# A change to a kernel

A Trainium2 kernel in raw Bass. Each change is traced through the code before it is run; then its result is given, and at the end why.

## The inputs

From the reference program:

~~~python
kernel_name = 'mk_gnn_ffn_d2_gnn_r16_4999b5'
~~~

The reference program's inputs, by name, type and shape:

~~~text
x: float32 [3125, 256]
src: int32 [100000]
dst: int32 [100000]
edge_attr_128: float32 [100000, 128]
L0_gnn_Wn: float32 [256, 256]
L0_gnn_bn: float32 [256]
L0_gnn_We: float32 [256, 128]
L0_gnn_be: float32 [256]
L0_gnn_attn: float32 [1, 1, 256]
L0_ffn_Wr: float32 [256, 8]
L0_ffn_W1s: float32 [256, 1024]
L0_ffn_b1s: float32 [1024]
L0_ffn_W2s: float32 [1024, 256]
L0_ffn_b2s: float32 [256]
L0_ffn_W1p: float32 [8, 256, 1024]
L0_ffn_b1p: float32 [8, 1024]
L0_ffn_W2p: float32 [8, 1024, 256]
L0_ffn_b2p: float32 [8, 256]
L1_gnn_W1: float32 [256, 1024]
L1_gnn_att_src1: float32 [4, 256]
L1_gnn_att_dst1: float32 [4, 256]
L1_gnn_b1: float32 [1024]
L1_gnn_gn_w: float32 [1024]
L1_gnn_gn_b: float32 [1024]
L1_gnn_gn_ms: float32 [1024]
L1_gnn_W2: float32 [1024, 256]
L1_gnn_att_src2: float32 [1, 256]
L1_gnn_att_dst2: float32 [1, 256]
L1_gnn_b2: float32 [256]
L1_ffn_router_w: float32 [8, 256]
L1_ffn_w1: float32 [8, 256, 256]
L1_ffn_b1: float32 [8, 256]
L1_ffn_w2: float32 [8, 256, 256]
L1_ffn_b2: float32 [8, 256]
~~~

## The kernel

This version passes the check below. Parts that the changes do not touch are left out, as marked.

~~~python
from contextlib import ExitStack
import concourse.bass as bass
from concourse import mybir
F32 = mybir.dt.float32
BF16 = mybir.dt.bfloat16
F16 = mybir.dt.float16
I32 = mybir.dt.int32
ALU = mybir.AluOpType
ACT = mybir.ActivationFunctionType
AX_X = mybir.AxisListType.X
P = 128
BIG = 1.0e30
# ... lines 13 to 15 left out
NT = -(-N_NODES // P)
# ... lines 17 to 20 left out
EW = EC * P
ER = -(-N_EDGES // EW)
# ... lines 23 to 41 left out
    def sb(self, name, shape, dt=F32):
        return self.ctx.enter_context(self.nc.sbuf_tensor(f"{self.tag}_{name}", shape, dt))
    def ps(self, name, shape, dt=F32):
# ... lines 45 to 51 left out
def wait_alone(eng, sem, value):
    eng.wait_ge(sem, value)
    eng.nop(nofuse=True)
# ... lines 55 to 84 left out
def project_nodes(nc, sems, tag, X, ident, weights, width, finish, xT_all=None):
    with ExitStack() as ctx:
# ... lines 87 to 122 left out
        def _(pool):
            pool.wait_ge(s_rstd, 1)
            with strides(pool, NT, UNROLL) as i:
                for u in range(UNROLL):
                    wait_alone(pool, finished, i + (u + 1))
                    nc.gpsimd.tensor_tensor(xn[:, u, :], X[:, at(i + u), :].rearrange("p o d -> p (o d)"),
                                            mv[:, at(i + u), 0].to_broadcast([P, D]), ALU.subtract).then_inc(centred, 1)
                    wait_alone(pool, centred, i + (u + 1))
                    nc.gpsimd.tensor_tensor(xn[:, u, :], xn[:, u, :], rstd[:, at(i + u)].to_broadcast([P, D]),
                                            ALU.mult).then_inc(xn_ready, 1)
# ... lines 133 to 173 left out
def edge_constants(nc, sems, g, src, dst, dpad, srclo):
    with ExitStack() as ctx:
# ... lines 176 to 236 left out
        def _(dve):
# ... lines 238 to 262 left out
            for out, other in ((g.start_bias, prev), (g.end_bias, nxt)):
                link(nc.vector.tensor_tensor(out[:, :], dst_f[:, :], other[:, :], ALU.not_equal))
                link(nc.vector.tensor_scalar(out[:, :], out[:, :], -BIG, None, ALU.mult))
        turns = [(g.hi, hi_f), (g.lo, lo_f), (g.key, key_f)]
        @block.tensor
        def _(pe):
            pe.wait_ge(ready, 1)
            for n, (_, row) in enumerate(turns):
# ... lines 271 to 279 left out
        def _(act):
            for n, (lane, _) in enumerate(turns):
                for t in range(EC):
                    m = n * EC + t
                    act.wait_ge(turned_ready, m + 1)
                    nc.scalar.activation(lane[:, t:CH:EC], turned[m % 2][:, 0:ER], ACT.Copy).then_inc(copied, 1)
def gnn0_project(nc, sems, g, X, a):
    with ExitStack() as ctx:
# ... lines 288 to 297 left out
        with ExitStack() as inner:
# ... lines 299 to 313 left out
            def _(dve):
                dve.wait_ge(loaded, 96)
                nc.vector.tensor_tensor(bias[:, :], bn[:, :], be[:, :], ALU.add)
                for c in range(KD):
                    nc.vector.tensor_scalar(attn_wide[:, c, :], g.ones[:, :], attn[:, c:c + 1], None,
                                            ALU.mult).then_inc(bias_ready, 1)
# ... lines 320 to 352 left out
def edge_softmax(nc, sems, g, a):
# ... lines 354 to 358 left out
    with ExitStack() as ctx:
# ... lines 360 to 385 left out
        top = k.sb("top", [ER, EW])
# ... lines 387 to 392 left out
        part = [k.sb(f"part{n}", [ER, EW]) for n in range(3)]
        block = ctx.enter_context(nc.Block())
        @block.sync
        def _(sp):
            with strides(sp, rounds, 2) as r:
                for u in range(2):
                    sp.wait_ge(scaled_ready, r + (u + 1))
                    rows = attr[bass.ds((r + u) * (AT_ONCE * P), AT_ONCE * P), :].rearrange("(c p) d -> p c d", p=P)
                    for half in (slice(0, P // 2), slice(P // 2, P)):
                        sp.dma_start(raw[half, u, :, :], rows[half, :, :]).then_inc(attr_in[u], 16)
# ... lines 403 to 408 left out
        def _(pool):
            pool.sem_inc(scaled_ready, 2)
            def scale(u, n):
                return nc.gpsimd.tensor_tensor(scaled[:, u, :, :], raw[:, u, :, :],
                                               g.v[:, :].rearrange("p (o d) -> p o d", o=1).to_broadcast([P, n, P]),
                                               ALU.mult)
# ... lines 415 to 426 left out
        def _(act):
# ... lines 428 to 433 left out
            for t in range(EC):
                act.wait_ge(turned_ready, t + 1)
                nc.scalar.activation(score_r[:, t * P:(t + 1) * P], turned[t % 2][0:ER, 0:P], ACT.Copy).then_inc(copied, 1)
            act.wait_ge(diff_ready, 1)
            nc.scalar.activation(prob[:, :], top[:, :], ACT.Exp).then_inc(prob_ready, 1)
            for n in range(3):
                for t in range(EC):
                    m = (n + 1) * EC + t
                    act.wait_ge(turned_ready, m + 1)
                    nc.scalar.activation(g.PT[:, t:CH:EC, n], turned[m % 2][:, 0:ER], ACT.Copy).then_inc(copied, 1)
        @block.tensor
        def _(pe):
# ... lines 446 to 469 left out
            for n in range(3):
                pe.wait_ge(split_ready, n + 1)
                for t in range(EC):
                    m = (n + 1) * EC + t
                    pe.wait_ge(copied, m - 1)
                    nc.tensor.transpose(turned[m % 2][:, 0:ER], part[n][:, t * P:(t + 1) * P],
                                        g.ident[0:ER, 0:ER]).then_inc(turned_ready, 1)
        @block.vector
        def _(dve):
            link = linked(dve, step)
            link(nc.vector.tensor_copy(parts[:, 0, :], g.HS[:, :]))
            link(nc.vector.tensor_tensor(left[:, :], g.HS[:, :], parts[:, 0, :], ALU.subtract))
            link(nc.vector.tensor_copy(parts[:, 1, :], left[:, :]))
            link(nc.vector.tensor_tensor(left[:, :], left[:, :], parts[:, 1, :], ALU.subtract))
# ... lines 484 to 492 left out
            def select(r, u):
                chunks = bass.ds((r + u) * LOOK, LOOK)
                nc.vector.tensor_tensor(pick_hi[:, u, :, :],
                                        g.hi[:, chunks].rearrange("p (c o) -> p c o", o=1).to_broadcast([P, LOOK, NT]),
                                        g.iota_hi[:, :].rearrange("p (o h) -> p o h", o=1).to_broadcast([P, LOOK, NT]),
# ... lines 498 to 500 left out
                nc.vector.tensor_tensor(picked[:, u, :, :], pick_hi[:, u, :, :],
                                        sums[u][:, 0:LOOK * NT].rearrange("p (c h) -> p c h", h=NT),
                                        ALU.mult).then_inc(sel_step, 1)
# ... lines 504 to 524 left out
            nc.vector.scalar_tensor_tensor(out=score[:, :], in0=ea[:, :], scalar=0.01, in1=ea[:, :],
                                           op0=ALU.mult, op1=ALU.max).then_inc(score_ready, 1)
# ... lines 527 to 542 left out
            link(nc.vector.tensor_tensor_scan(top[:, ::-1], g.end_bias[:, ::-1], run[:, ::-1], -BIG, ALU.add, ALU.max))
            carry_over(1, g.end_bias, top, 0,
                       lambda: nc.vector.tensor_tensor_scan(carry[:, 0:ER][:, ::-1], lines[:, 0:ER][:, ::-1],
                                                            lines[:, ER:2 * ER][:, ::-1], -BIG, ALU.add, ALU.max))
            link(nc.vector.tensor_tensor_scan(top[:, ::-1], g.end_bias[:, ::-1], run[:, ::-1], carry_in[:, 0:1],
                                              ALU.add, ALU.max))
            nc.vector.tensor_tensor(top[:, :], score_r[:, :], top[:, :], ALU.subtract).then_inc(diff_ready, 1)
            dve.wait_ge(prob_ready, 1)
            for n in range(3):
                link(nc.vector.tensor_copy(part_h[:, :], prob[:, :]))
                nc.vector.tensor_copy(part[n][:, :], part_h[:, :]).then_inc(split_ready, 1)
                link(nc.vector.tensor_tensor(prob[:, :], prob[:, :], part_h[:, :], ALU.subtract))
RING = 16
WEIGHTED_BY_DVE = 0
def edge_matrices(nc, sems, g, X):
    with ExitStack() as ctx:
# ... lines 559 to 591 left out
        def _(dve):
            link = linked(dve, step)
            nc.vector.memset(zeros[:, :], 0.0).then_inc(zeroed, 1)
            def hot(b, c, item):
# ... lines 596 to 599 left out
                for n in range(WEIGHTED_BY_DVE):
                    nc.vector.tensor_scalar(lane[:, at(slot), n + 1, :], g.iota_lo[:, :], g.lo[:, at(c)],
                                            g.PT[:, at(c), n], ALU.is_equal, ALU.mult)
# ... lines 603 to 608 left out
            for t in range(NT):
                nc.vector.tensor_scalar(new[:, t % 2, :], agg[:, t + 1, 0:D], rden[:, t:t + 1], 0.0,
                                        ALU.mult, ALU.max).then_inc(new_step, 1)
# ... lines 612 to 614 left out
        def _(pool):
# ... lines 616 to 618 left out
            def weigh(b, c, item):
                slot = item % RING
                wait_alone(pool, hot_ready, item + 1)
                nc.gpsimd.tensor_tensor(lane[:, at(slot), 4 - n:4, :].rearrange("p o n l -> p (o n) l"),
                                        lane[:, at(slot), 0, :].to_broadcast([P, n, P]),
                                        g.PT[:, at(c), 3 - n:3].rearrange("p o n -> p (o n)").rearrange(
                                            "p (n o) -> p n o", o=1).to_broadcast([P, n, P]),
                                        ALU.mult).then_inc(weighted_ready, 1)
# ... lines 627 to 667 left out
        def _(act):
            act.sem_inc(drained, 2)
            act.sem_inc(agg_kept, 1)
            def keep(i):
                nc.scalar.activation(agg[:, at(i), :], abank[0][:, 0:D + 1], ACT.Copy).then_inc(agg_kept, 1)
            with act.Fori(0, NT) as i:
                act.wait_ge(stored, i * 16 + 16)
                for s in range(SUB):
# ... lines 676 to 680 left out
                    nc.scalar.activation(counts[:, at(i % 2), :].rearrange("p o (h d) -> p (o h) d", d=P)[:, :, mine],
                                         cbank[s % 2][:, 0:JW].rearrange("p (h j) -> p h j", j=DB),
                                         ACT.Copy).then_inc(counts_ready, 1)
                    nc.scalar.activation(AT[:, :, mine], wbank[s % 2][:, 0:JW].rearrange("p (h j) -> p h j", j=DB),
                                         ACT.Copy).then_inc(drained, 1)
# ... lines 686 to 688 left out
        def _(sp):
            sp.wait_ge(AT_clear, 2)
            for q in range(0, SLOT_TILES, GROUP):
                sp.dma_start(g.slot_rows[q * P:(q + GROUP) * P, :].rearrange("(t p) d -> p t d", p=P),
                             no_rows[:, :].rearrange("p (o d) -> p o d", o=1).to_broadcast([P, GROUP, D])
# ... lines 694 to 702 left out
H1 = 4
SLOPE1 = 0.2
def gnn1_tables(nc, sems, g, X, a):
    with ExitStack() as ctx:
        k = Names(nc, ctx, sems, "tab1")
        wa = k.sb("wa", [P, KD, 2 * H1])
        with ExitStack() as inner:
# ... lines 710 to 717 left out
            def _(sp):
                sp.dma_start(g.W1[:, :, :], a["L1_gnn_W1"].rearrange("(k p) n -> p k n", p=P)).then_inc(loaded, 16)
                for n, name in enumerate(("L1_gnn_att_src1", "L1_gnn_att_dst1")):
# ... lines 721 to 724 left out
            def _(dve):
                link = linked(dve, step)
                dve.wait_ge(loaded, 64)
                for n in range(2):
                    for c in range(KD):
                        link(nc.vector.tensor_tensor(prod[:, :, :], att[n][:, :, :],
                                                     g.W1[:, c, :].rearrange("p (h c) -> p h c", h=H1), ALU.mult))
# ... lines 732 to 742 left out
        def finish(i, psum, xn):
            nc.vector.tensor_copy(g.XN[:, at(i), 0:D], xn)
            return nc.vector.tensor_copy(g.AL[:, at(i), :], psum[:, 0:2 * H1])
        project_nodes(nc, sems, "ln1", X, g.ident, lambda c: wa[:, c, :], 2 * H1, finish)
    rows_of(nc, sems, "rows1", g, g.AL, 2 * H1, g.al_rows)
def rows_of(nc, sems, tag, g, table, n, dram):
    with ExitStack() as ctx:
# ... lines 750 to 761 left out
        def _(act):
            for j in range(n):
                act.wait_ge(turned_ready, j + 1)
                nc.scalar.activation(row[:, j, :], turned[j % 2][:, 0:P], ACT.Copy).then_inc(copied, 1)
        @block.sync
        def _(sp):
            for j in range(n):
                sp.wait_ge(copied, j + 1)
                sp.dma_start(dram[j].rearrange("(t p) -> t p", p=P), row[:, j, :]).then_inc(stored, 16)
# ... lines 771 to 776 stand in the diff
        C = k.sb("C", [P, 2, NT * P])
        ar = k.sb("ar", [P, 2, H1, P])
        work = [k.sb(f"work{b}", [P, NT * P]) for b in range(2)]
        A = [k.sb(f"A{b}", [P, NT, P]) for b in range(2)]
# ... lines 781 to 786 stand in the diff
        aggT = [k.sb(f"aggT{b}", [P, D]) for b in range(2)]
        h1t = k.sb("h1t", [P, H1 * KD, P])
        absT = k.ps("absT", [P, 4096], BF16)
# ... lines 790 to 798 stand in the diff
        def tiles(eng, body):
            body(0, first=True)
            body(1)
            with eng.Fori(2, NT - 1) as i:
                body(i)
# ... lines 804 to 809 stand in the diff
                         every_lane(g.al_rows[0:H1, :].rearrange("h n -> (h n)"), H1 * NT * P)).then_inc(rows_in, 16)
            def load(i):
                sp.dma_start(C[:, parity(i), :].rearrange("p o n -> p (o n)"),
                             g.ct[at(i), :, :].rearrange("o p n -> p (o n)")).then_inc(c_in, 16)
                sp.dma_start(ar[:, parity(i), :, :].rearrange("p o h d -> p (o h) d"),
                             g.al_rows[H1:2 * H1, bass.ds(i * P, P)].rearrange("(o h) d -> o h d", o=1)
                             .to_broadcast([P, H1, P])).then_inc(c_in, 16)
# ... lines 817 to 823 stand in the diff
                    store(i - 1)
            def store(i):
                sp.wait_ge(o_ready, i * UN + UN)
                sp.dma_start(g.h1[at(i), :, :].rearrange("o p n -> p (o n)"),
                             h1t[:, :, :].rearrange("p j d -> p (j d)")).then_inc(stored, 16)
            load(0)
            tiles(sp, body)
            store(NT - 1)
            sp.wait_ge(stored, NT * 16)
        @block.gpsimd
        def _(pool):
            def body(i, first=False, last=False):
# ... lines 836 to 848 stand in the diff
            def scale_sums(i, h, early):
                act.wait_ge(rd_ready, i * UN + h + 1)
                if not early:
                    act.wait_ge(turned_ready, i * UN + h - 1)
                nc.scalar.activation(aggn[h % 2][:, :], agg[h % 2][:, 0:D], ACT.Copy,
                                     scale=rd[:, h % 2:h % 2 + 1]).then_inc(s_ready, 1)
            def copy_turned(i, h, early):
                act.wait_ge(turned_ready, i * UN + h + 1)
                if not early:
                    act.wait_ge(out_ready, i * UN + h)
                nc.scalar.activation(aggT[h % 2][:, :], fin[:, 0:D], ACT.Copy).then_inc(t_ready, 1)
            def keep_out(i, h, first_tile):
                act.wait_ge(out_ready, i * UN + h + 1)
                if h == 0 and not first_tile:
                    act.wait_ge(stored, i * 16)
                for c in range(KD):
                    j = h * KD + c
                    last = nc.scalar.activation(h1t[:, j, :], fin[:, D + c * P:D + (c + 1) * P], ACT.Identity,
                                                bias=g.b1c[:, j:j + 1])
                last.then_inc(o_ready, 1)
            def absents(i, first=False):
                wait_alone(act, loops_in, i + 1)
                if not first:
# ... lines 872 to 877 stand in the diff
                for by, do in ((2, scale_sums), (3, copy_turned), (4, keep_out)):
                    ti, th = back(i, h, by)
                    if (first and h < by) or (over and h - by >= H1):
                        continue
                    start = isinstance(ti, int) and ti == 0
# ... lines 883 to 894 stand in the diff
        @block.tensor
        def _(pe):
            def turn_absent(i, first=False):
                pe.wait_ge(absent_ready, i + 1)
                if not first:
                    pe.wait_ge(tops_ready, i)
                for t in range(NT):
                    last = nc.tensor.transpose(absT[:, t * P:(t + 1) * P], absent[:, t * P:(t + 1) * P],
                                               g.ident16[:, :])
                last.then_inc(absT_ready, 1)
            def spread_max(i):
# ... lines 906 to 919 stand in the diff
            def turn_sums(i, h, before=2):
                n = i * UN + h
                pe.wait_ge(s_ready, n + 1)
                if before > 0:
                    pe.wait_ge(t_ready, n)
                if before > 1:
                    pe.wait_ge(o_ready, n - 1)
# ... lines 927 to 930 left out
            def times_w1(i, h, early):
                n = i * UN + h
                pe.wait_ge(t_ready, n + 1)
                if not early:
                    pe.wait_ge(o_ready, n)
                for o in range(KD):
                    for c in range(KD):
                        last = nc.tensor.matmul(fin[:, D + o * P:D + (o + 1) * P],
                                                g.W1[:, c, (h * KD + o) * P:(h * KD + o + 1) * P],
                                                aggT[h % 2][:, c * P:(c + 1) * P],
                                                start=(c == 0), stop=(c == KD - 1))
# ... lines 942 to 952 stand in the diff
                        turn_sums(i - 1, H1 - 1)
                    if h >= 2:
                        times_w1(i, h - 2, first and h == 2)
                    elif not first:
                        times_w1(i - 1, H1 + h - 2, False)
                    if h == 0 and not last:
                        turn_absent(i + 1)
            turn_absent(0, first=True)
            spread_max(0)
# ... lines 962 to 966 left out
        def _(dve):
            def self_loops(i):
                dve.wait_ge(c_in, i * 32 + 32)
                mine = C[:, parity(i), bass.ds(i * P, P)].rearrange("p o n -> p (o n)")
                nc.vector.tensor_tensor(mine, mine, g.ident[:, :], ALU.add).then_inc(loops_in, 1)
            def top(i, h):
                if h == 0:
                    wait_alone(dve, absT_ready, i + 1)
                else:
                    wait_alone(dve, step, i * (H1 + 2) + h)
                nc.vector.tensor_tensor_reduce(out=absent[:, :], in0=als[:, h, :], in1=absT[:, 0:NT * P], scale=1.0,
                                               scalar=-3.0e38, op0=ALU.subtract, op1=ALU.max,
                                               accum_out=mx[:, h:h + 1]).then_inc(step, 1)
            def tops(i):
                per = H1 + 2
                dve.wait_ge(step, i * per + H1)
                nc.vector.tensor_tensor(m[:, :], mx[:, :], g.AL[:, at(i), H1:2 * H1].rearrange("p o h -> p (o h)"),
                                        ALU.add).then_inc(step, 1)
                dve.wait_ge(step, i * per + H1 + 1)
                nc.vector.scalar_tensor_tensor(out=m[:, :], in0=m[:, :], scalar=SLOPE1, in1=m[:, :],
                                               op0=ALU.mult, op1=ALU.max).then_inc(step, 1)
                dve.wait_ge(step, i * per + H1 + 2)
# ... lines 989 to 1013 stand in the diff
                if not early:
                    dve.wait_ge(s_ready, n - 1)
# ... lines 1016 to 1048 stand in the diff
def normalise_hidden(nc, sems, g, a):
    J = H1 * KD
    with ExitStack() as ctx:
        k = Names(nc, ctx, sems, "norm")
        hT = k.sb("hT", [P, NT, J, P])
        par_rows = k.sb("par_rows", [3 * J, P])
        par = k.sb("par", [P, 3, J])
        w2 = k.sb("w2", [P, J, D + 2])
# ... lines 1057 to 1074 left out
        def _(sp):
            for n, name in enumerate(("L1_gnn_gn_w", "L1_gnn_gn_b", "L1_gnn_gn_ms")):
                sp.dma_start(par_rows[n * J:(n + 1) * J, :], a[name].rearrange("(j p) -> j p", p=P)).then_inc(loaded, 16)
            sp.dma_start(w2[:, :, 0:D], a["L1_gnn_W2"].rearrange("(j p) n -> p j n", p=P)).then_inc(loaded, 16)
            for n, name in enumerate(("L1_gnn_att_src2", "L1_gnn_att_dst2")):
# ... lines 1080 to 1085 left out
        def _(dve):
            link = linked(dve, step)
            dve.wait_ge(loaded, 96)
            for n in range(2):
                link(nc.vector.tensor_tensor(prod[:, :, :], w2[:, :, 0:D],
                                             att[n][:, :].rearrange("p (o c) -> p o c", o=1).to_broadcast([P, J, D]),
                                             ALU.mult))
# ... lines 1093 to 1099 left out
            link(nc.vector.tensor_scalar(mean[:, :], mean[:, :], 1.0 / N_NODES, None, ALU.mult))
            link(nc.vector.tensor_tensor(shift[:, :], mean[:, :], par[:, 2, :], ALU.mult))
            nc.vector.tensor_scalar(shift[:, :], shift[:, :], -1.0, None, ALU.mult).then_inc(shift_ready, 1)
# ... lines 1103 to 1105 left out
            nc.vector.tensor_scalar(var[:, :], var[:, :], 1.0 / N_NODES, 1e-5, ALU.mult, ALU.add).then_inc(var_ready, 1)
            dve.wait_ge(std_ready, 1)
            link(nc.vector.reciprocal(scale[:, :], std[:, :]))
            link(nc.vector.tensor_tensor(scale[:, :], scale[:, :], par[:, 0, :], ALU.mult))
            link(nc.vector.tensor_tensor(bias[:, :], scale[:, :], shift[:, :], ALU.mult))
            nc.vector.tensor_tensor(bias[:, :], bias[:, :], par[:, 1, :], ALU.add).then_inc(scale_ready, 1)
            dve.sem_inc(p_taken, 2)
            with strides(dve, NT, UNROLL) as i:
                for u in range(UNROLL):
                    dve.wait_ge(p_ready, i + (u + 1 + UNROLL))
                    nc.vector.tensor_copy(g.XN[:, at(i + u), 0:D], prod_bank[u % 2][:, 0:D])
                    nc.vector.tensor_copy(g.AL[:, at(i + u), 0:2], prod_bank[u % 2][:, D:D + 2]).then_inc(p_taken, 1)
        @block.scalar
        def _(act):
            act.wait_ge(shift_ready, 1)
            n = 0
            for j in range(J):
                for part, (t0, t1, width) in enumerate(((0, NT // 2, P), (NT // 2, NT - 1, P), (NT - 1, NT, N_LAST))):
# ... lines 1124 to 1126 left out
                    last = nc.scalar.activation(out, hT[:, t0:t1, j, 0:width], ACT.Square, bias=shift[:, j:j + 1],
                                                accum_out=sq[:, part, j:j + 1])
# ... lines 1129 to 1153 left out
    rows_of(nc, sems, "rows2", g, g.AL, 2, g.al_rows)
CBUF = 4
def gat_single(nc, sems, g, X, a):
    with ExitStack() as ctx:
# ... lines 1158 to 1160 left out
        C = k.sb("C", [P, CBUF, NT * P])
        ar = k.sb("ar", [P, CBUF, P])
        work = [k.sb(f"work{b}", [P, NT * P]) for b in range(2)]
        A = [k.sb(f"A{b}", [P, NT, P]) for b in range(2)]
# ... lines 1165 to 1172 left out
        mrow = k.ps("mrow", [P, 512])
        names = ("rows_in c_in loops_in absent_ready absT_ready tops_ready mrow_ready u_ready v_ready w_ready "
                 "e_ready A_ready head_done added step rd_ready")
        (rows_in, c_in, loops_in, absent_ready, absT_ready, tops_ready, mrow_ready, u_ready, v_ready, w_ready,
         e_ready, A_ready, head_done, added, step, rd_ready) = (k.sem(n) for n in names.split())
# ... lines 1178 to 1192 left out
        def _(sp):
            sp.dma_start(als[:, :], every_lane(g.al_rows[0], NT * P)).then_inc(rows_in, 16)
            sp.dma_start(b2row[:, :], every_lane(a["L1_gnn_b2"], D)).then_inc(rows_in, 16)
            def load(i):
                sp.dma_start(C[:, slot(i), :].rearrange("p o n -> p (o n)"),
                             g.ct[at(i), :, :].rearrange("o p n -> p (o n)")).then_inc(c_in, 16)
                sp.dma_start(ar[:, slot(i), :].rearrange("p o d -> p (o d)"),
                             every_lane(g.al_rows[1, bass.ds(i * P, P)], P)).then_inc(c_in, 16)
            def body(i, b):
                if near_end(i, 3):
                    return
                if not (isinstance(i, int) and i < 1):
                    sp.wait_ge(A_ready, i)
                sp.wait_ge(c_in, i * 32 + 96)
                load(i + 3)
            load(0)
            sp.wait_ge(c_in, 32)
            load(1)
            sp.wait_ge(c_in, 64)
# ... lines 1212 to 1214 left out
        def _(pool):
            def body(i, b):
                if not (isinstance(i, int) and i < 2):
                    wait_alone(pool, A_ready, i - 1)
                wait_alone(pool, c_in, i * 32 + 32)
                nc.gpsimd.tensor_tensor(work[b][:, :].rearrange("p (t d) -> p t d", d=P),
                                        g.AL[:, :, 0:1].to_broadcast([P, NT, P]),
                                        ar[:, slot(i), :].to_broadcast([P, NT, P]), ALU.add).then_inc(u_ready, 1)
            tiles(pool, body)
        @block.scalar
        def _(act):
            def absents(i):
                wait_alone(act, loops_in, i + 1)
                if not (isinstance(i, int) and i == 0):
                    wait_alone(act, absT_ready, i)
                nc.scalar.activation(absent[:, :], C[:, slot(i), :].rearrange("p o n -> p (o n)"), ACT.Relu,
                                     scale=-BIG, bias=g.big[:, 0:1]).then_inc(absent_ready, 1)
            def body(i, b):
                act.wait_ge(w_ready, i + 1)
                nc.scalar.activation(work[b][:, :], work[b][:, :], ACT.Exp).then_inc(e_ready, 1)
# ... lines 1235 to 1240 left out
        def _(pe):
            def turn_absent(i):
                pe.wait_ge(absent_ready, i + 1)
                if not (isinstance(i, int) and i == 0):
                    pe.wait_ge(tops_ready, i)
# ... lines 1246 to 1248 left out
                last.then_inc(absT_ready, 1)
            def spread_max(i):
                pe.wait_ge(tops_ready, i + 1)
                nc.tensor.matmul(mrow[:, 0:P], g.ones[:, :], m_diag[:, :], start=True, stop=True).then_inc(mrow_ready, 1)
            def body(i, b):
                if not near_end(i, 1):
                    spread_max(i + 1)
                if not near_end(i, 2):
                    turn_absent(i + 2)
                pe.wait_ge(A_ready, i + 1)
                if not (isinstance(i, int) and i < 2):
                    pe.wait_ge(added, i - 1)
                for t in range(NT):
                    last = nc.tensor.matmul(agg[b][:, 0:D + 1], A[b][:, t, :], g.XN[:, t, :],
                                            start=(t == 0), stop=(t == NT - 1))
                last.then_inc(head_done, 1)
            turn_absent(0)
            spread_max(0)
# ... lines 1267 to 1269 left out
        def _(dve):
            PER = 3
            def self_loops(i):
                dve.wait_ge(c_in, i * 32 + 32)
                mine = C[:, slot(i), bass.ds(i * P, P)].rearrange("p o n -> p (o n)")
                nc.vector.tensor_tensor(mine, mine, g.ident[:, :], ALU.add).then_inc(loops_in, 1)
            def top(i):
                wait_alone(dve, absT_ready, i + 1)
                if not (isinstance(i, int) and i == 0):
                    wait_alone(dve, step, i * PER)
                nc.vector.tensor_tensor_reduce(out=junk[:, :], in0=als[:, :], in1=absT[:, 0:NT * P], scale=1.0,
                                               scalar=-3.0e38, op0=ALU.subtract, op1=ALU.max,
                                               accum_out=mx[:, :]).then_inc(step, 1)
                dve.wait_ge(step, i * PER + 1)
                nc.vector.tensor_tensor(m[:, :], mx[:, :], g.AL[:, at(i), 1], ALU.add).then_inc(step, 1)
                dve.wait_ge(step, i * PER + 2)
                nc.vector.scalar_tensor_tensor(out=m[:, :], in0=m[:, :], scalar=SLOPE1, in1=m[:, :],
                                               op0=ALU.mult, op1=ALU.max).then_inc(step, 1)
                dve.wait_ge(step, i * PER + 3)
                nc.vector.tensor_scalar(m_diag[:, :], g.ident[:, :], m[:, 0:1], None, ALU.mult).then_inc(tops_ready, 1)
            def less_max(i, b):
                dve.wait_ge(u_ready, i + 1)
                nc.vector.scalar_tensor_tensor(out=work[b][:, :], in0=work[b][:, :], scalar=SLOPE1,
                                               in1=work[b][:, :], op0=ALU.mult, op1=ALU.max).then_inc(v_ready, 1)
                dve.wait_ge(v_ready, i + 1)
                dve.wait_ge(mrow_ready, i + 1)
                w3 = work[b][:, :].rearrange("p (t d) -> p t d", d=P)
                nc.vector.tensor_tensor(w3, w3, mrow[:, 0:P].rearrange("p (o d) -> p o d", o=1)
                                        .to_broadcast([P, NT, P]), ALU.subtract).then_inc(w_ready, 1)
            def weigh(i, b):
                dve.wait_ge(e_ready, i + 1)
                if not (isinstance(i, int) and i < 2):
                    dve.wait_ge(head_done, i - 1)
                nc.vector.scalar_tensor_tensor(out=A[b][:, :, :].rearrange("p t d -> p (t d)"),
                                               in0=work[b][:, :], scalar=1.0,
                                               in1=C[:, slot(i), :].rearrange("p o n -> p (o n)"),
                                               op0=ALU.min, op1=ALU.mult).then_inc(A_ready, 1)
            def add_output(i, b):
                dve.wait_ge(head_done, i + 1)
                nc.vector.reciprocal(rd[:, :], agg[b][:, D:D + 1]).then_inc(rd_ready, 1)
                dve.wait_ge(rd_ready, i + 1)
                nc.vector.scalar_tensor_tensor(out=X[:, at(i), :], in0=agg[b][:, 0:D], scalar=rd[:, 0:1],
                                               in1=X[:, at(i), :], op0=ALU.mult, op1=ALU.add).then_inc(added, 1)
            def body(i, b):
                less_max(i, b)
                if not near_end(i, 2):
                    self_loops(i + 2)
                if not near_end(i, 1):
                    top(i + 1)
# ... lines 1319 to 1321 left out
            dve.wait_ge(rows_in, 32)
            self_loops(0)
            self_loops(1)
            top(0)
# ... lines 1326 to 1329 left out
            nc.vector.tensor_tensor(X[:, :, :], X[:, :, :], b2row[:, :].rearrange("p (o d) -> p o d", o=1)
                                    .to_broadcast([P, NT, D]), ALU.add)
E = 8
def moe(nc, sems, tag, g, X, F, router, w1, b1, w2, b2, shared=None, residual=False):
    KF = F // P
    S = 0 if shared is None else 1
# ... lines 1336 to 1361 left out
def load_router(nc, sems, tag, g, wr, router, b1c, b1, b2r, b2, shared, KF):
    S = 0 if shared is None else 1
    rows = (E + S) * KF
    with ExitStack() as ctx:
# ... lines 1366 to 1371 left out
        transposed = router.shape[0] == E
# ... lines 1373 to 1400 left out
def route(nc, sems, tag, g, X, logits, m, b2r, n_exp, S):
    shape = [P, NT, E]
    weight = m.weight
    def over_experts(t):
        return t[:, :].rearrange("p (t o) -> p t o", o=1).to_broadcast(shape)
    with ExitStack() as ctx:
        k = Names(nc, ctx, sems, tag + "_top")
        prob = k.sb("prob", shape)
        rest = k.sb("rest", shape)
        same = k.sb("same", shape)
        first = [k.sb(f"first{n}", shape) for n in range(2)]
# ... lines 1412 to 1424 left out
        both = k.sb("both", shape)
        rank = k.sb("rank", [P, E])
        top = k.sb("top", [P, NT])
# ... lines 1428 to 1442 left out
        def _(act):
            act.wait_ge(shifted, 1)
            nc.scalar.activation(prob[:, :, :], rest[:, :, :], ACT.Exp).then_inc(exp_ready, 1)
            for t in range(NT):
                act.wait_ge(turned_ready, t + 1)
                nc.scalar.activation(wT[:, t, :], turned[t % 2][0:n_exp, 0:P], ACT.Copy).then_inc(wT_ready, 1)
        @block.vector
        def _(dve):
            link = linked(dve, step)
            link(nc.vector.tensor_reduce(top[:, :], logits[:, :, :], AX_X, ALU.max))
            nc.vector.tensor_tensor(rest[:, :, :], logits[:, :, :], over_experts(top), ALU.subtract).then_inc(shifted, 1)
# ... lines 1454 to 1456 left out
            link(nc.vector.tensor_tensor(prob[:, :, :], prob[:, :, :], over_experts(total), ALU.mult))
            link(nc.vector.tensor_copy(rest[:, :, :], prob[:, :, :]))
            dve.wait_ge(rank_ready, 2)
            for n in range(2):
                link(nc.vector.tensor_reduce(top[:, :], rest[:, :, :], AX_X, ALU.max))
                link(nc.vector.tensor_tensor(same[:, :, :], rest[:, :, :], over_experts(top), ALU.is_equal))
                link(nc.vector.tensor_tensor(same[:, :, :], same[:, :, :],
                                             rank[:, :].rearrange("p (o e) -> p o e", o=1).to_broadcast(shape), ALU.mult))
                link(nc.vector.tensor_reduce(top[:, :], same[:, :, :], AX_X, ALU.max))
                link(nc.vector.tensor_tensor(first[n][:, :, :], same[:, :, :], over_experts(top), ALU.is_equal))
                if n == 0:
                    link(nc.vector.tensor_copy(both[:, :, :], first[0][:, :, :]))
                    link(nc.vector.scalar_tensor_tensor(out=rest[:, :, :], in0=first[0][:, :, :], scalar=-2.0,
                                                        in1=rest[:, :, :], op0=ALU.mult, op1=ALU.add))
# ... lines 1471 to 1474 left out
            link(nc.vector.tensor_tensor(prob[:, :, :], prob[:, :, :], both[:, :, :], ALU.mult))
# ... lines 1476 to 1480 left out
            nc.vector.tensor_tensor(weight[:, :, S:n_exp], prob[:, :, :], over_experts(total), ALU.mult).then_inc(weight_ready, 1)
# ... lines 1482 to 1485 left out
            link(nc.vector.tensor_tensor_scan(run[:, :, :].rearrange("p e t -> p (e t)"),
                                              not_first[:, :, :].rearrange("p e t -> p (e t)"),
                                              count[:, :, :].rearrange("p e t -> p (e t)"), 0.0, ALU.mult, ALU.add))
            link(nc.vector.tensor_tensor(place[:, :, :], run[:, :, :], count[:, :, :], ALU.subtract))
# ... lines 1490 to 1496 left out
            link(nc.vector.tensor_tensor_scan(ends[:, :], ones[:, 0:E], tiles[:, :], 0.0, ALU.mult, ALU.add))
            link(nc.vector.memset(m.tile_range[:, :], 0))
            link(nc.vector.tensor_copy(m.tile_range[0:1, 1:E + 1], ends[0:1, :]))
            link(nc.vector.tensor_tensor(ends[:, :], ends[:, :], tiles[:, :], ALU.subtract))
            link(nc.vector.tensor_scalar(ends[:, :], ends[:, :], float(P), None, ALU.mult))
            link(nc.vector.tensor_tensor(place[:, :, :], place[:, :, :],
                                         ends[:, :].rearrange("p (e o) -> p e o", o=1).to_broadcast([P, E, NT]), ALU.add))
            for n in range(2):
                link(nc.vector.tensor_tensor(rest[:, :, :], first[n][:, :, :],
                                             place[:, :, :].rearrange("p e t -> p t e"), ALU.mult))
                link(nc.vector.tensor_reduce(top[:, :], rest[:, :, :], AX_X, ALU.add))
                link(nc.vector.tensor_copy(m.slot[:, n, :], top[:, :]))
                link(nc.vector.tensor_tensor(rest[:, :, :], first[n][:, :, :], weight[:, :, S:n_exp], ALU.mult))
# ... lines 1510 to 1534 left out
GROUP = 5
BEFORE = 2 * GROUP
def experts(nc, sems, tag, g, X, m, w1, w2, shared, KF, n_exp):
# ... lines 1538 to 1540 left out
    before = BEFORE if S else 0
    groups = NT // GROUP
    slot_groups = SLOT_TILES // GROUP
    with ExitStack() as ctx:
# ... lines 1545 to 1554 left out
        rows_in = [k.sem(f"rows_in{b}") for b in range(2)]
# ... lines 1556 to 1572 left out
        def _(sp):
# ... lines 1574 to 1583 left out
            for q in range(slot_groups):
                if q >= 2:
                    sp.wait_ge(turned_ready, (q - 1) * GROUP)
                sp.dma_start(m.xn[:, (q % 2) * GROUP:(q % 2 + 1) * GROUP, :],
                             g.slot_rows[q * GROUP * P:(q + 1) * GROUP * P, :].rearrange("(t p) d -> p t d", p=P)
                             ).then_inc(rows_in[q % 2], 16)
# ... lines 1590 to 1595 left out
            half = slot_groups // 2 * GROUP
            for part in (slice(0, half), slice(half, SLOT_TILES)):
                sp.dma_start(g.slot_rows[part.start * P:part.stop * P, :].rearrange("(t p) d -> p t d", p=P),
                             xgT[:, part, :]).then_inc(stored, 16)
# ... lines 1600 to 1613 left out
        def _(pe):
# ... lines 1615 to 1634 left out
            with strides(pe, slot_groups, 2) as q:
                for u in range(2):
                    pe.wait_ge(rows_in[u], q * 8 + 16)
# ... lines 1638 to 1674 left out
        def _(dve):
# ... lines 1676 to 1695 left out
            def combine(q):
                dve.wait_ge(gathered[q], 2 * GROUP * 16)
                for n in range(2):
                    if q + n > 0:
                        dve.wait_ge(added, (q * 2 + n) * GROUP)
                    for t in range(q * GROUP, (q + 1) * GROUP):
                        nc.vector.scalar_tensor_tensor(out=X[:, t, :], in0=xgT[:, 2 * t + n, :],
                                                       scalar=m.slot_weight[:, n, t:t + 1], in1=X[:, t, :],
                                                       op0=ALU.mult, op1=ALU.add).then_inc(added, 1)
# ... lines 1705 to 1762 left out
            g.AL = e.sb("AL", [P, NT, 2 * H1])
# ... lines 1764 to 1786 left out
_OUT = ((N_NODES, D), "float32")
def kernel(**inputs):
# ... lines 1789 to 1798 left out
    shape, dtype = _OUT
# ... lines 1800 to 1803 left out
~~~

## The check

Each version is built for the chip and then run in the instruction-level simulator with its race detector on. The run must end, and the outputs must be finite and agree with the reference within bounds. A version can fail by a data race, a semaphore race, a deadlock, NaN or inf, wrong values, a read of memory that it has not written, or a refusal by the build. The simulator fills memory that was never written with NaN and refuses most reads of bytes that still belong to an earlier tile.

## Change 1, to the kernel above

~~~diff
--- before.py
+++ after.py
@@ -771,6 +771,7 @@
             sp.wait_ge(stored, n * 16)
 def gat_heads(nc, sems, g):
     UN = H1
+    halves = (slice(0, NT // 2 + 1), slice(NT // 2 + 1, NT))
     with ExitStack() as ctx:
         k = Names(nc, ctx, sems, "gat1")
         als = k.sb("als", [P, H1, NT * P])
@@ -781,6 +782,7 @@
         absent = k.sb("absent", [P, NT * P], BF16)
         mx = k.sb("mx", [P, H1])
         m = k.sb("m", [P, H1])
+        m_row = k.sb("m_row", [P, H1, P])
         m_diag = k.sb("m_diag", [P, H1, P])
         rd = k.sb("rd", [P, 2])
         aggn = [k.sb(f"aggn{b}", [P, D]) for b in range(2)]
@@ -790,9 +792,9 @@
         agg = [k.ps(f"agg{b}", [P, 512]) for b in range(2)]
         mrow = k.ps("mrow", [P, 512])
         fin = k.ps("fin", [P, 512])
-        names = ("rows_in c_in loops_in absent_ready absT_ready tops_ready mrow_ready u_ready v_ready w_ready "
+        names = ("rows_in c_in loops_in absent_ready absT_ready tops_ready mrow_ready mrow_kept u_ready v_ready w_ready "
                  "e_ready A_ready head_done rd_ready s_ready turned_ready t_ready out_ready o_ready stored step")
-        (rows_in, c_in, loops_in, absent_ready, absT_ready, tops_ready, mrow_ready, u_ready, v_ready, w_ready,
+        (rows_in, c_in, loops_in, absent_ready, absT_ready, tops_ready, mrow_ready, mrow_kept, u_ready, v_ready, w_ready,
          e_ready, A_ready, head_done, rd_ready, s_ready, turned_ready, t_ready, out_ready, o_ready, stored,
          step) = (k.sem(n) for n in names.split())
         block = ctx.enter_context(nc.Block())
@@ -804,6 +806,10 @@
             body(NT - 1, last=True)
         def parity(i):
             return at(i % 2)
+        def flat(t, half):
+            return t[:, half.start * P:half.stop * P]
+        def by_tile(t, half):
+            return flat(t, half).rearrange("p (t d) -> p t d", d=P)
         @block.sync
         def _(sp):
             sp.dma_start(als[:, :, :].rearrange("p h n -> p (h n)"),
@@ -817,7 +823,7 @@
             def body(i, first=False, last=False):
                 if not last:
                     if not first:
-                        sp.wait_ge(A_ready, i * UN)
+                        sp.wait_ge(A_ready, i * UN * 2)
                     sp.wait_ge(c_in, i * 32 + 32)
                     load(i + 1)
                 if not first:
@@ -836,13 +842,23 @@
                 for h in range(H1):
                     n = i * UN + h
                     if not (first and h < 2):
-                        wait_alone(pool, A_ready, n - 1)
+                        wait_alone(pool, A_ready, n * 2 - 2)
                     if h == 0:
                         wait_alone(pool, c_in, i * 32 + 32)
-                    nc.gpsimd.tensor_tensor(
-                        work[h % 2][:, :].rearrange("p (t d) -> p t d", d=P),
-                        g.AL[:, :, h:h + 1].to_broadcast([P, NT, P]),
-                        ar[:, parity(i), h, :].to_broadcast([P, NT, P]), ALU.add).then_inc(u_ready, 1)
+                    for half in halves:
+                        shape = [P, half.stop - half.start, P]
+                        nc.gpsimd.tensor_tensor(by_tile(work[h % 2], half),
+                                                g.AL[:, half, h:h + 1].to_broadcast(shape),
+                                                ar[:, parity(i), h, :].to_broadcast(shape),
+                                                ALU.add).then_inc(u_ready, 1)
+                    if h == 0:
+                        wait_alone(pool, mrow_kept, i + 1)
+                    for part, half in enumerate(halves):
+                        wait_alone(pool, v_ready, n * 2 + part + 1)
+                        w3 = by_tile(work[h % 2], half)
+                        nc.gpsimd.tensor_tensor(w3, w3, m_row[:, h, :].rearrange("p (o d) -> p o d", o=1)
+                                                .to_broadcast([P, half.stop - half.start, P]),
+                                                ALU.subtract).then_inc(w_ready, 1)
             tiles(pool, body)
         @block.scalar
         def _(act):
@@ -872,6 +888,12 @@
                     wait_alone(act, tops_ready, i)
                 nc.scalar.activation(absent[:, :], C[:, parity(i), :].rearrange("p o n -> p (o n)"), ACT.Relu,
                                      scale=-BIG, bias=g.big[:, 0:1]).then_inc(absent_ready, 1)
+            def keep_max(i, first=False):
+                act.wait_ge(mrow_ready, i + 1)
+                if not first:
+                    act.wait_ge(w_ready, i * UN * 2)
+                nc.scalar.activation(m_row[:, :, :].rearrange("p h d -> p (h d)"), mrow[:, 0:H1 * P],
+                                     ACT.Copy).then_inc(mrow_kept, 1)
             def back(i, h, by):
                 return (i + (h - by) // H1, (h - by) % H1)
             def ends(i, h, first=False, over=False):
@@ -883,12 +905,17 @@
                     do(ti, th, start and {scale_sums: th < 2, copy_turned: th < 1, keep_out: True}[do])
             def body(i, first=False, last=False):
                 for h in range(H1):
-                    act.wait_ge(w_ready, i * UN + h + 1)
-                    nc.scalar.activation(work[h % 2][:, :], work[h % 2][:, :], ACT.Exp).then_inc(e_ready, 1)
+                    for part, half in enumerate(halves):
+                        act.wait_ge(w_ready, (i * UN + h) * 2 + part + 1)
+                        nc.scalar.activation(flat(work[h % 2], half), flat(work[h % 2], half),
+                                             ACT.Exp).then_inc(e_ready, 1)
                     ends(i, h, first)
+                    if h == H1 - 1 and not last:
+                        keep_max(i + 1)
                     if h == 0 and not last:
                         absents(i + 1)
             absents(0, first=True)
+            keep_max(0, first=True)
             tiles(act, body)
             for h in range(H1, H1 + 4):
                 ends(NT - 1, h, over=True)
@@ -906,14 +933,14 @@
                 pe.wait_ge(tops_ready, i + 1)
                 nc.tensor.matmul(mrow[:, 0:H1 * P], g.ones[:, :], m_diag[:, :, :].rearrange("p h d -> p (h d)"),
                                  start=True, stop=True).then_inc(mrow_ready, 1)
-            def head(i, h, early, middle=None):
+            def head(i, h, early):
                 n = i * UN + h
-                pe.wait_ge(A_ready, n + 1)
+                pe.wait_ge(A_ready, n * 2 + 1)
                 if not early:
                     pe.wait_ge(s_ready, n - 1)
                 for t in range(NT):
-                    if t == NT // 2 + 1 and middle is not None:
-                        middle()
+                    if t == halves[1].start:
+                        pe.wait_ge(A_ready, n * 2 + 2)
                     last = nc.tensor.matmul(agg[h % 2][:, 0:D + 1], A[h % 2][:, t, :], g.XN[:, t, :],
                                             start=(t == 0), stop=(t == NT - 1))
                 last.then_inc(head_done, 1)
@@ -942,11 +969,9 @@
                 last.then_inc(out_ready, 1)
             def body(i, first=False, last=False):
                 for h in range(H1):
-                    middle = None
                     if h == H1 - 1 and not last:
-                        def middle():
-                            spread_max(i + 1)
-                    head(i, h, first and h < 2, middle)
+                        spread_max(i + 1)
+                    head(i, h, first and h < 2)
                     if h >= 1:
                         turn_sums(i, h - 1, h - 1 if first else 2)
                     elif not first:
@@ -989,25 +1014,23 @@
                 for h in range(H1):
                     last = nc.vector.tensor_scalar(m_diag[:, h, :], g.ident[:, :], m[:, h:h + 1], None, ALU.mult)
                 last.then_inc(tops_ready, 1)
-            def less_max(i, h):
-                dve.wait_ge(u_ready, i * UN + h + 1)
-                nc.vector.scalar_tensor_tensor(out=work[h % 2][:, :], in0=work[h % 2][:, :], scalar=SLOPE1,
-                                               in1=work[h % 2][:, :], op0=ALU.mult, op1=ALU.max).then_inc(v_ready, 1)
-                dve.wait_ge(v_ready, i * UN + h + 1)
-                if h == 0:
-                    dve.wait_ge(mrow_ready, i + 1)
-                w3 = work[h % 2][:, :].rearrange("p (t d) -> p t d", d=P)
-                nc.vector.tensor_tensor(w3, w3, mrow[:, h * P:(h + 1) * P].rearrange("p (o d) -> p o d", o=1)
-                                        .to_broadcast([P, NT, P]), ALU.subtract).then_inc(w_ready, 1)
+            def leaky(i, h):
+                for part, half in enumerate(halves):
+                    dve.wait_ge(u_ready, (i * UN + h) * 2 + part + 1)
+                    w = flat(work[h % 2], half)
+                    nc.vector.scalar_tensor_tensor(out=w, in0=w, scalar=SLOPE1, in1=w, op0=ALU.mult,
+                                                   op1=ALU.max).then_inc(v_ready, 1)
             def weigh(i, h, early):
                 n = i * UN + h
-                dve.wait_ge(e_ready, n + 1)
-                if not early:
-                    dve.wait_ge(head_done, n - 1)
-                nc.vector.scalar_tensor_tensor(out=A[h % 2][:, :, :].rearrange("p t d -> p (t d)"),
-                                               in0=work[h % 2][:, :], scalar=1.0,
-                                               in1=C[:, parity(i), :].rearrange("p o n -> p (o n)"),
-                                               op0=ALU.min, op1=ALU.mult).then_inc(A_ready, 1)
+                for part, half in enumerate(halves):
+                    dve.wait_ge(e_ready, n * 2 + part + 1)
+                    if not early and part == 0:
+                        dve.wait_ge(head_done, n - 1)
+                    nc.vector.scalar_tensor_tensor(out=A[h % 2][:, half, :].rearrange("p t d -> p (t d)"),
+                                                   in0=flat(work[h % 2], half), scalar=1.0,
+                                                   in1=C[:, parity(i), half.start * P:half.stop * P]
+                                                   .rearrange("p o n -> p (o n)"),
+                                                   op0=ALU.min, op1=ALU.mult).then_inc(A_ready, 1)
             def invert(i, h, early):
                 n = i * UN + h
                 dve.wait_ge(head_done, n + 1)
@@ -1016,33 +1039,29 @@
                 nc.vector.reciprocal(rd[:, h % 2:h % 2 + 1], agg[h % 2][:, D:D + 1]).then_inc(rd_ready, 1)
             def body(i, first=False, last=False):
                 for h in range(H1):
-                    if h + 1 < H1:
-                        less_max(i, h + 1)
+                    leaky(i, h)
                     if h >= 2:
                         invert(i, h - 2, first)
                     elif not first:
                         invert(i - 1, H1 + h - 2, False)
+                    if not last:
+                        if h == 0:
+                            self_loops(i + 1)
+                        elif h == 1:
+                            top(i + 1, 0)
+                        elif h == 2:
+                            top(i + 1, 1)
+                            top(i + 1, 2)
+                        else:
+                            top(i + 1, 3)
+                            tops(i + 1)
                     weigh(i, h, first and h < 2)
-                    if last:
-                        continue
-                    if h == 0:
-                        self_loops(i + 1)
-                    elif h == 1:
-                        top(i + 1, 0)
-                    elif h == 2:
-                        top(i + 1, 1)
-                        top(i + 1, 2)
-                    else:
-                        top(i + 1, 3)
-                        tops(i + 1)
-                        less_max(i + 1, 0)
             self_loops(0)
             dve.wait_ge(loops_in, 1)
             dve.wait_ge(rows_in, 16)
             for h in range(H1):
                 top(0, h)
             tops(0)
-            less_max(0, 0)
             tiles(dve, body)
             invert(NT - 1, H1 - 2, False)
             invert(NT - 1, H1 - 1, False)
~~~

### Trace

1. Hunks in order.
- `halves` splits the NT chunks at `NT // 2 + 1`.
- `m_row` is a new SBUF tile [128, 4, 128] fp32, 2 KiB per partition.
- `mrow_kept` is a new semaphore in both name lists.
- `flat` and `by_tile` slice `work`.
- SP waits `A_ready` for `i * UN * 2`.
- Pool: add in halves (`u_ready` 2 per head), then subtract of `m_row` in halves (`w_ready` 2 per head).
- ACT: `keep_max` copies `mrow` (PSUM) to `m_row`; Exp in halves (`e_ready` 2 per head).
- PE: `head` waits `A_ready` 2n+1 and 2n+2; `spread_max(i + 1)` runs before head 3 instead of inside it.
- DVE: `less_max` becomes `leaky`; `weigh` in halves; the next tile's self loops and tops run before `weigh`; the last `less_max` calls are dropped.

2. Counts. With n = 4i+h, each of u, v, w, e and A rises by 2 per head, 8 per tile.
- Pool reuse of `work[h % 2]` needs head n-2 weighed: (n-2+1)*2 = 2n-2, matching `wait_alone(pool, A_ready, n * 2 - 2)`. At n=2 that is 2; at n=4 (tile 1) it is 6, so heads 0 to 2.
- SP at i=1 waits 8, all of tile 0.
- `leaky`, the Exp and `weigh` wait 2n+part+1: tile 0 head 0 gives 1 and 2; tile 2 head 3 (n=11) gives 23 and 24.
- `head_done`, `s_ready` and `rd_ready` stay at one per head, and their waits still say n-1 or n+1. No stale count remains on a doubled semaphore.

3. Is any new operand illegal? Pool subtracts `m_row`, which is SBUF. The Trainium skill's PSUM page bars GpSimd from PSUM, and `keep_max` exists for that: ACT reads `mrow`, which it may. 512 fp32 is one bank. `m_row[:, h, :]` broadcasts to [P, len, P], as does the sliced `ar`. The flattened destination `A[h % 2][:, half, :]` is contiguous in the partition, and so are the `flat(work)` and C slices. Lengths agree: (NT//2+1)*128, then the rest.

4. Who writes `m_row` before its first read? `keep_max(0, first=True)` runs after `absents(0)` on ACT. It waits `mrow_ready` 1, from `spread_max(0)`, itself after `tops(0)`. Pool head 0 has `wait_alone(pool, mrow_kept, i + 1)`, so 1. Heads 1 to 3 come later on the Pool queue, behind the same wait. Rewrite: `keep_max(i + 1)` waits `w_ready` for (i+1)*8, every subtract of tile i; for i=0, 8. Closed both ways.

5. Does PE overwrite `mrow` while ACT reads it? DVE no longer waits on `mrow_ready`. `spread_max(i+1)` waits `tops_ready` i+2. DVE issues `tops(i + 1)` at h=3, after `weigh(i,0)`, which waited `e_ready` 8i+1. That Exp waited `w_ready`, and the Pool subtract waited `mrow_kept` i+1, attached to the ACT copy itself. The copy is complete before the matmul. The same chain orders `m_diag`: `tops(i+1)` writes it only after `mrow_kept` i+1, hence after `mrow_ready` i+1. The removed wait is replaced transitively.

6. `work` hand-offs for one half: Pool add (u), DVE leaky (v), Pool subtract (w), ACT Exp (e), DVE weigh (A), Pool add of head n+2. Each successor waits on its predecessor's count. Could Pool subtract half 0 while DVE is in half 1? Those bytes are disjoint. Could the Pool subtract read what another Q7 core wrote? Operands are broadcast only along the free dimension, so each core stays on its own partitions, and `v_ready` was awaited anyway. Closed.

7. `A[h % 2]`: part 0 waits `head_done` n-1, so head n-2 is finished; part 1 follows on the same queue. PE reads chunks below `halves[1].start` after 2n+1, and at that chunk executes `pe.wait_ge(A_ready, n * 2 + 2)`. `X`-side rows of `g.XN` are untouched. Each `agg` accumulation group owns its bank, and no other matmul is now placed inside it.

8. Is there a cycle through the early self loops? DVE (i,0) runs `self_loops(i+1)` before `weigh(i,0)`, needing `load(i+1)`. SP waits `A_ready` 8i, met by tile i-1. Before that, SP had to pass `store(i-2)`, needing `o_ready` from ACT (i-1,3), whose ends need nothing of tile i. For i=0 SP waits only `c_in` 32. The load overwrites the C and `ar` slots of tile i-1, both finished at `A_ready` 8i. Closed.

9. Is there a cycle through `top(i+1,0)`, now ahead of `weigh(i,1)`? It needs `turn_absent(i+1)`, last on PE (i,0). PE first passes `head(i,0)` (weighed at DVE (i,0)) and `turn_sums(i-1,3)`, which needs `scale_sums(i-1,3)` at ACT (i,1). That follows Exp(i,1), hence the Pool subtract, hence `leaky(i,1)`, and needs `rd_ready` from `invert(i-1,3)`. Both `leaky(i, h)` and that invert precede the top in DVE (i,1). Pool's add of (i,1) needs only head (i-1,3) weighed. `turn_sums` also wants `t_ready` of (i-1,2) and `o_ready` of (i-1,1), produced by the same ACT ends from PE (i-1,3) work. `absents(i+1)` at ACT (i,0) needs `loops_in` i+2, from DVE (i,0). No edge returns to `weigh(i,1)`.

10. Is there a cycle at h=3? ACT `keep_max(i+1)` needs `spread_max(i+1)` on PE, after PE (i,2). PE (i,2) needs `scale_sums(i,1)`, `copy_turned(i,0)` and `keep_out(i-1,3)`, all in ACT's ends at (i,3), which stand before `keep_max`. Their inputs are `invert(i,1)` at DVE (i,3), before the tops, and PE (i,1). `spread_max` needs `tops(i+1)`, placed before `weigh(i,3)` and free of it. DVE's `invert(i,1)` needs `head(i,1)`, weighed at DVE (i,1). `keep_max` waits `w_ready` 8i+8, from Pool subtracts that need only `leaky(i,3)`. Pool then starts tile i+1: it adds head 0 after A 8i+6 and waits `mrow_kept` i+2, free by then. `weigh(i,3)` needs `e_ready` 8i+8, issued before `keep_max`. Closed.

11. Ends. In the last tile DVE skips self loops and tops, ACT skips `keep_max`, and PE skips `spread_max`, so there are NT of each: prologue one plus NT-1. `ends(NT - 1, h, over=True)` and the two final inverts are unchanged. First tile: PE (0,0) has no `turn_sums`, and `turn_absent(1)` waits `tops_ready` 1 from the prologue.

12. Other orders moved by the reordering: `absT` is read by DVE tops and rewritten after `tops_ready`. `mx` and `m` keep their `step` waits, 6 per tile. Every changed semaphore is raised only by compute instructions of one engine, so no wait can be met by different increments. Values: the copy of `mrow` is fp32 to fp32, and the subtract and Exp are the same per element.

13. Forecast: no fault was found. The riskiest access is the rewrite of `mrow` with DVE's `mrow_ready` wait gone; it is closed by `wait_alone(pool, mrow_kept, i + 1)` feeding `w_ready`, `e_ready`, `weigh` and then `tops`. The reordered DVE body stays free of a cycle because `leaky` and `invert` stand before the tops. The version should pass; the residual risk lies in omitted lines.

Verdict before the run: it passes the check (chance of passing: 90 in 100).

### Result

The version passed the check.

## Why change 1 passed

A near version deadlocked:

~~~text
DeadlockException: Deadlock detected!
simulate(): machine quiescent with 5 timeline(s) still parked — deadlock:
  Core 0: PE waits for ACT, ACT waits for PE.
  The program has branches, so an instruction said to be still to come may never run.
  Core 0: PE is stuck at I-7035 (EventSemaphore, just before kernel.py:955): gat1_s_ready (Sem132) is 1 and must be >= 2. ACT I-6616 (Activation, kernel.py:869) would add 1, but comes 2 instructions after I-6613, where ACT is stuck; 14 more instructions would add to it.
[cut]
~~~

From that version to this one:

~~~diff
--- before.py
+++ after.py
@@ -910,7 +910,7 @@
                         nc.scalar.activation(flat(work[h % 2], half), flat(work[h % 2], half),
                                              ACT.Exp).then_inc(e_ready, 1)
+                    ends(i, h, first)
                     if h == H1 - 1 and not last:
                         keep_max(i + 1)
-                    ends(i, h, first)
                     if h == 0 and not last:
                         absents(i + 1)
~~~

The riskiest place is ACT's fourth head. `keep_max(i + 1)` waits for `mrow_ready`, and `spread_max(i + 1)` produces it on PE only after PE's head 2 work. That work includes `turn_sums(i, 1)`, which waits for `s_ready` from `scale_sums(i, 1)`. With `back(i, h, 2)`, that call is issued in ACT's `ends(i, 3)`. So `ends(i, h, first)` must stand before `keep_max(i + 1)`, as it does here.

The near version swaps these two lines. In tile 0, `turn_sums(0, 1)` has n = 1 and needs `s_ready` 2, while only `scale_sums(0, 0)` has run. This matches "gat1_s_ready (Sem132) is 1 and must be >= 2". The increment belongs to ACT I-6616, behind I-6613, where ACT is stuck. I-6613 is likely `act.wait_ge(mrow_ready, i + 1)` in `keep_max(1)`; the message does not name its semaphore. PE waits for ACT and ACT waits for PE.

The deciding rule comes from code and message: a wait holds back everything later on its own queue, so an increment that the awaited engine needs first must be issued before that wait. The DVE side stays open too: `leaky` and `invert` precede the tops.

On a chip. No chip run of this version is shown, and a pass in the simulator leaves that open.

The trace in hindsight. The forecast was right. Step 10 decided it: it places `scale_sums(i,1)`, `copy_turned(i,0)` and `keep_out(i-1,3)` in ACT's ends at (i,3), "which stand before `keep_max`", and the near version's deadlock is what the reverse order gives. Step 13 names the `mrow` rewrite as the riskiest access; the near run shows a deadlock on the ACT order instead, which step 10 had closed. The doubled counts of step 2 recompute correctly: 2n-2 gives 2 at n=2 and 6 at n=4, and tile 2 head 3 gives 23 and 24. The pass settles for the simulator the doubts over cycles and over the omitted lines, among them the end of `turn_sums`, where no printed line shows the `turned_ready` increment that steps 9 and 10 rely on.

To carry over. When a change adds a wait on another engine to a software-pipelined queue, check that the delayed stages issued in the same slot, on which that engine depends before it can signal, stand ahead of the new wait.
